# A change to a kernel

A Trainium2 kernel in raw Bass. Each change is traced through the code before it is run; then its result is given, and at the end why.

## The inputs

From the reference program:

~~~python
kernel_name = 'mk_xattn_ffn_d4_seqx_r4_b090d6'
~~~

The reference program's inputs, by name, type and shape:

~~~text
x: float32 [2, 1024, 256]
ctx_1024: float32 [2, 77, 256]
fside_Bx16xSxS2_0: float32 [2, 16, 1024, 77]
mask_Bx1xS2_ik0: int32 [2, 1, 77]
mask_Bx1xSxS2_bf0: bool [2, 1, 1024, 77]
L0_xattn_Wq: float32 [1024, 256]
L0_xattn_bq: float32 [1024]
L0_xattn_Wk: float32 [1024, 256]
L0_xattn_bk: float32 [1024]
L0_xattn_Wv: float32 [1024, 256]
L0_xattn_bv: float32 [1024]
L0_xattn_Wo: float32 [256, 1024]
L0_xattn_bo: float32 [256]
L0_ffn_W_in: float32 [256, 1024]
L0_ffn_b_in: float32 [1024]
L0_ffn_W_out: float32 [1024, 256]
L0_ffn_b_out: float32 [256]
L1_xattn_Wq: float32 [256, 256]
L1_xattn_Wk: float32 [256, 256]
L1_xattn_Wv: float32 [256, 256]
L1_xattn_Wo: float32 [256, 256]
L1_xattn_W1: float32 [1024, 256]
L1_xattn_b1: float32 [1024]
L1_xattn_W2: float32 [256, 1024]
L1_xattn_b2: float32 [256]
L1_xattn_g1: float32 [256]
L1_xattn_be1: float32 [256]
L1_xattn_g2: float32 [256]
L1_xattn_be2: float32 [256]
L1_ffn_ln1_g: float32 [256]
L1_ffn_ln1_b: float32 [256]
L1_ffn_w_qkv: float32 [256, 768]
L1_ffn_b_qkv: float32 [768]
L1_ffn_w_o: float32 [256, 256]
L1_ffn_b_o: float32 [256]
L1_ffn_ln2_g: float32 [256]
L1_ffn_ln2_b: float32 [256]
L1_ffn_gate_w: float32 [256, 8]
L1_ffn_gate_b: float32 [8]
L1_ffn_W1: float32 [8, 256, 1024]
L1_ffn_b1: float32 [8, 1024]
L1_ffn_W2: float32 [8, 1024, 256]
L1_ffn_b2: float32 [8, 256]
L2_ffn_Wg: float32 [256, 8]
L2_ffn_bg: float32 [8]
L2_ffn_W1: float32 [8, 256, 1024]
L2_ffn_b1: float32 [8, 1024]
L2_ffn_W2: float32 [8, 1024, 256]
L2_ffn_b2: float32 [8, 256]
L3_xattn_wq: float32 [256, 256]
L3_xattn_bq: float32 [256]
L3_xattn_wk: float32 [256, 256]
L3_xattn_bk: float32 [256]
L3_xattn_wv: float32 [256, 256]
L3_xattn_bv: float32 [256]
L3_xattn_wo: float32 [256, 256]
L3_xattn_bo: float32 [256]
L3_ffn_Wr: float32 [256, 8]
L3_ffn_br: float32 [8]
L3_ffn_W1: float32 [8, 256, 1024]
L3_ffn_W2: float32 [8, 1024, 256]
~~~

## The kernel

This version passes the check below. Parts that the changes do not touch are left out, as marked.

~~~python
from contextlib import ExitStack, nullcontext
import concourse.bass as bass
from concourse import mybir
ALU = mybir.AluOpType
ACT = mybir.ActivationFunctionType
F32 = mybir.dt.float32
BF16 = mybir.dt.bfloat16
F16 = mybir.dt.float16
I32 = mybir.dt.int32
U8 = mybir.dt.uint8
AX = mybir.AxisListType.X
P = 128
BATCH, SEQ, D = 2, 1024, 256
TOK = BATCH * SEQ
NT = TOK // P
KD = D // P
KEYS = 77
MAIN = 64
REST = KEYS - MAIN
HEADS, DK = 16, 16
FF = 1024
FB = FF // P
EXPERTS = 8
CH = 512
NCH = TOK // CH
ROW = D + EXPERTS
PLACES = (EXPERTS * NT + 2) * P
RING = 4
EPS = 1e-5
NEG = -1e9
SEM_RANGES = (range(130, 175), range(175, 220))
LONG_SEMS = 220
EXPERT_BASE = 98272
ROUND = 12582912.0
class Core:
    def __init__(self, nc, ctx, dram):
        self.nc, self.dram = nc, dram
        sb = lambda name, shape, dt=F32: ctx.enter_context(nc.sbuf_tensor(name, shape, dt))
        self.x = sb("x_resid", [P, NT, D])
        self.rows = sb("x_norm", [P, NT, ROW])
        self.xn = self.rows[:, :, 0:D]
        self.xnT = sb("x_normT", [P, KD, TOK])
        self.ctxT = sb("ctxT_sb", [P, KD, BATCH * KEYS])
        self.ident = sb("ident", [P, P])
        self.stats, self.moments, self.rstd = sb("stats", [P, NT, 6]), sb("moments", [P, NT, 2]), sb("rstd", [P, NT])
        self.half = sb("minus_half", [P, 1])
        self.ps = ctx.enter_context(nc.psum_tensor("banks", [P, 8, CH], F32))
        self.side, self.taken, self.long = 0, 0, LONG_SEMS
        self.arrivals = {}
        self.expert_in = [self.lasting_semaphore(f"expert_in{v}") for v in range(4)]
        self.stream_stored, self.stores = self.lasting_semaphore("stream_stored"), 0
        self.reloaded, self.reloads = [self.lasting_semaphore(f"reloaded{g}") for g in range(NCH)], 0
    def lasting_semaphore(self, name):
        self.long += 1
        return self.nc.alloc_semaphore(name=name, num=self.long - 1)
    def arrival_counter(self, name):
        if name not in self.arrivals:
            self.arrivals[name] = [self.lasting_semaphore(f"{name}_in"), 0]
        return self.arrivals[name]
    def keep_busy(self, pe, bank, times):
        for _ in range(times):
            pe.matmul(self.ps[:, bank, 0:2 * P], self.ident[:], self.ident[:].unsqueeze(1).broadcast_to([P, 2, P]), start=True, stop=True)
    def store_stream(self, sp, stream, g):
        own = slice(4 * g, 4 * g + 4)
        sp.dma_start(stream.rearrange("(t p) d -> p t d", p=P)[:, own], self.x[:, own]).then_inc(self.stream_stored, 16)
        self.stores += 16
    def semaphore(self, ctx, name):
        s = self.nc.alloc_semaphore(name=name, num=SEM_RANGES[self.side][self.taken])
# ... lines 69 to 78 stand in the diff
    nc, dram = core.nc, core.dram
    core.inputs_in = core.lasting_semaphore("inputs_in")
    nc.sync.dma_start(core.x[:], dram["x"].rearrange("b (t p) d -> p (b t) d", p=P)).then_inc(core.inputs_in, 16)
    nc.sync.dma_start(core.ident[:], dram["identity"]).then_inc(core.inputs_in, 16)
    nc.sync.dma_start(core.ctxT[:], dram["ctxT"].rearrange("(k p) n -> p k n", p=P)).then_inc(core.inputs_in, 16)
class Loads:
    def __init__(self, core, ctx, name, counter=None):
        self.core, self.ctx, self.name = core, ctx, name
        self.counter, self.total, self.target = core.arrival_counter(counter or name), 0, None
        self.arrived = self.counter[0]
        self.at = {}
    def place(self, n, shape, dt=F32):
        self.at[n] = self.ctx.enter_context(self.core.nc.sbuf_tensor(f"{self.name}_{n}", shape, dt))
        self.total += 16
    def place_at(self, n, ap):
        self.at[n] = ap
        self.total += 16
    def fetch(self, eng, n, source):
        if self.target is None:
            self.counter[1] += self.total
            self.target = self.counter[1]
        eng.dma_start(self.at[n][:], source).then_inc(self.arrived, 16)
    def wait(self, eng):
        eng.wait_ge(self.arrived, self.target)
    def __getitem__(self, n):
        return self.at[n]
def layer_norm(core, name, src, dst, dstT=None, affineT=None, gain=None, shift=None, first=False, fetch=None, arrivals=None):
    nc = core.nc
    with ExitStack() as ctx:
        sb = lambda n, shape, dt=F32: ctx.enter_context(nc.sbuf_tensor(f"{name}_{n}", shape, dt))
        sem = lambda n: core.semaphore(ctx, f"{name}_{n}")
        stats, moments = sb("stats", [P, NT, 6]), sb("moments", [P, NT, 2])
        std, rstd = sb("std", [P, NT]), sb("rstd", [P, NT])
        stats_done, moments_done, std_done, rstd_done = sem("stats"), sem("moments"), sem("std"), sem("rstd")
        tile_normed, transposed, evacuated, gains_in = sem("normed"), sem("transposed"), sem("evac"), sem("gains")
        affine_done = sem("affine")
        if affineT is not None:
            gT, sT = affineT["gain"], affineT["shift"]
        if gain is not None:
            g_bc, s_bc = sb("gain", [P, D]), sb("shift", [P, D])
        block = core.stage(ctx)
        @block.sync
        def _(sp):
            if fetch is not None:
                fetch(sp)
            if gain is not None:
                sp.dma_start(g_bc[:], bcast(gain, P)).then_inc(gains_in, 16)
                sp.dma_start(s_bc[:], bcast(shift, P)).then_inc(gains_in, 16)
                sp.wait_ge(gains_in, 32)
        def evacuate(eng, is_act, g, k):
            out, in_ = dstT[:, k, g * CH:(g + 1) * CH], core.ps[:, 2 * g + k, :]
            if affineT is not None:
                if is_act:
                    return eng.activation(out, in_, ACT.Identity, bias=sT[:, k:k + 1], scale=gT[:, k:k + 1])
                return eng.tensor_scalar(out, in_, gT[:, k:k + 1], sT[:, k:k + 1], ALU.mult, ALU.add)
            return eng.copy(out, in_) if is_act else eng.tensor_copy(out, in_)
        @block.vector
        def _(dve):
            if first:
                dve.wait_ge(core.inputs_in, 48)
            for t in range(NT):
                if arrivals is not None and t % 4 == 0:
                    dve.wait_ge(arrivals[t // 4], 16 * core.reloads)
                dve.bn_stats(stats[:, t, :], src[:, t, :]).then_inc(stats_done, 1)
            for t in range(NT):
                dve.wait_ge(stats_done, t + 1)
                dve.bn_aggr(moments[:, t, :], stats[:, t, :]).then_inc(moments_done, 1)
            dve.wait_ge(moments_done, NT)
# ... lines 147 to 187 left out
def transpose_tokens(core, name, src, dstT):
    nc = core.nc
    with ExitStack() as ctx:
        transposed = core.semaphore(ctx, f"{name}_transposed")
        evacuated = core.semaphore(ctx, f"{name}_evac")
        block = core.stage(ctx)
# ... lines 194 to 211 left out
class RoutingConstants:
    def __init__(self, core, ctx):
        self.core, self.dram, self.loads = core, core.dram, Loads(core, ctx, "route")
        sb = lambda n, shape, dt=F32: ctx.enter_context(core.nc.sbuf_tensor(f"route_{n}", shape, dt))
# ... lines 216 to 219 left out
        self.ones, self.before, self.lanes = sb("ones", [P, P], BF16), sb("before_b", [P, P], BF16), sb("lanes", [P, P], F16)
# ... lines 221 to 223 left out
    def place_passing(self, ctx):
        sb = lambda n, shape: ctx.enter_context(self.core.nc.sbuf_tensor(f"route_{n}", shape, F32))
        self.loads.place_at("before", sb("before", [P, P]))
# ... lines 227 to 242 left out
        pool.tensor_copy(self.before[:], self.loads["before"][:]).then_inc(made, 1)
# ... lines 244 to 253 left out
class RoutedParams:
    def __init__(self, core, ctx, name, counter, gate_w, gate_b, b1=None, b2=None, affine=None):
        self.core, self.name, self.loads = core, name, Loads(core, ctx, f"{name}p", counter)
# ... lines 257 to 265 left out
        if b2 is not None:
            place("b2", [P, EXPERTS * D // P])
            sb = lambda n, shape, dt: ctx.enter_context(core.nc.sbuf_tensor(f"{name}_{n}", shape, dt))
# ... lines 269 to 302 left out
class Experts:
    def __init__(self, core, name, layer, w1, w2):
        self.core, self.name, self.w1_from, self.w2_from, self.base = core, name, w1, w2, 64 * layer
# ... lines 306 to 309 left out
    def keep(self, ctx, until):
        more = until - self.kept
        ctx.enter_context(self.core.nc.sbuf_tensor(f"{self.name}_kept{until}", [P, more, 2, KD * FF], F32, side="right"))
# ... lines 313 to 341 left out
class QuantisedWeights:
    def __init__(self, core, ctx):
        self.dram = core.dram
        sb = lambda n, shape, dt=F32: ctx.enter_context(core.nc.sbuf_tensor(f"qw_{n}", shape, dt))
# ... lines 346 to 359 left out
def query_softmax_attention(core, w, quant, route):
# ... lines 361 to 363 left out
    with ExitStack() as ctx:
        sb = lambda n, shape, dt=F32: ctx.enter_context(nc.sbuf_tensor(f"a0_{n}", shape, dt))
        sem = lambda n: core.semaphore(ctx, f"a0_{n}")
# ... lines 367 to 380 left out
        block = core.stage(ctx)
# ... lines 382 to 513 left out
def quantised_ffn(core, quant, fetch):
    nc, dram, ps = core.nc, core.dram, core.ps
    x, xn, xnT = core.x, core.xn, core.xnT
    with ExitStack() as ctx:
        sb = lambda n, shape, dt=F32: ctx.enter_context(nc.sbuf_tensor(f"q_{n}", shape, dt))
        sem = lambda n: core.semaphore(ctx, f"q_{n}")
# ... lines 520 to 534 left out
        block = core.stage(ctx)
# ... lines 536 to 670 left out
    def __init__(self, core, ctx, name, counter, wqT, wkT, wvT, woT, mask=None, bq=None, bk=None, bv=None, bo=None):
# ... lines 672 to 678 left out
        place("head_of", [P, 8])
        place("rest_of", [8 * REST, 8])
        if self.biased:
            place("bq", [P, KD])
            place("bk", [P, KD])
            place("bv", [P, D])
            place("bo", [P, D])
        if mask is not None:
            place("mask", [P, NT, KEYS], U8)
    def fetch(self, sp):
        fetch = self.loads.fetch
        fetch(sp, "wk", self.wkT.rearrange("(k p) d -> p k d", p=P))
        fetch(sp, "wv", self.wvT.rearrange("(k p) d -> p k d", p=P))
        fetch(sp, "head_of", self.dram["head_of"])
        fetch(sp, "rest_of", self.dram["rest_of"])
        if self.biased:
            fetch(sp, "bk", self.bk)
            fetch(sp, "bv", bcast(self.bv, P))
            fetch(sp, "bq", self.bq)
        fetch(sp, "wq", self.wqT.rearrange("(k p) d -> p k d", p=P))
        if self.mask is not None:
            fetch(sp, "mask", self.mask.rearrange("(t p) k -> p t k", p=P))
        fetch(sp, "wo", self.woT.rearrange("(k p) d -> p k d", p=P))
        if self.biased:
            fetch(sp, "bo", bcast(self.bo, P))
    def wait(self, eng):
        self.loads.wait(eng)
    def __getitem__(self, n):
        return self.loads[n]
def headed_cross_attention(core, name, w, out, bias=None, arrivals=None, fetch=None, stream=None, experts=None, early=0):
    nc, dram, ps = core.nc, core.dram, core.ps
    x, xn, xnT = core.x, core.xn, core.xnT
    W = BATCH * KEYS
    HW = 4 * KEYS
    QUADS, QROWS = 4, 2 * DK
    with ExitStack() as ctx:
        sb = lambda n, shape, dt=F32: ctx.enter_context(nc.sbuf_tensor(f"{name}_{n}", shape, dt))
        sem = lambda n: core.semaphore(ctx, f"{name}_{n}")
        head_of, quarter_of = w["head_of"], sb("quarter_of", [P, 2])
        qT = sb("qT", [P, KD, TOK])
        kbd = sb("kbd", [P, BATCH, KD, 2, KEYS])
        ctx_main, ctx_rest = sb("ctx_main", [P, KD, BATCH, 2, MAIN]), sb("ctx_rest", [P, KD, BATCH, 8, REST])
        v_main, v_rest = sb("v_main", [P, BATCH, 8, 2, DK]), sb("v_rest", [8 * REST, BATCH, 2, 8, DK])
        rest_of = w["rest_of"]
        s = sb("s", [P, 2, HEADS, KEYS])
        mx = sb("mx", [P, 2, HEADS])
        e, halves = sb("e", [P, 2, HEADS * KEYS]), sb("halves", [P, 2, HEADS, MAIN // 2])
        main_of = lambda t: e[:, t % 2, 0:HEADS * MAIN].rearrange("p (h k) -> p h k", k=MAIN)
        rest_part = lambda t: e[:, t % 2, HEADS * MAIN:HEADS * KEYS].rearrange("p (h k) -> p h k", k=REST)
        halved, rT_sb, rsT = sem("halved"), sem("rT_sb"), sb("rsT", [P, 2, KD * P])
        pT = sb("pT", [P, 2, 10, P])
        sums, rs, oT = sb("sums", [P, 2, HEADS]), sb("rs", [P, 2, HEADS, DK]), sb("oT", [P, 2, KD, P])
        rs_one, rs_wide = sb("rs_one", [P, 2, HEADS]), sem("rs_wide")
        if bias is not None:
            bt = sb("bt", [P, 3, HEADS, KEYS])
        else:
            mt, bt = w["mask"], sb("bt", [P, NT, KEYS])
        projection_bias = w.biased
        if projection_bias:
            bqT, bkT, bv_bc = w["bq"], w["bk"], w["bv"]
        bias_in = [sem(f"bias{i}") for i in range(3)]
        q_mm, q_sb, kv_mm, kbd_done, v_sb, zeros_done, ctx_done = (
            sem("q_mm"), sem("q_sb"), sem("kv_mm"), sem("kbd"), sem("v_sb"), sem("zeros"), sem("ctx"))
        stats, moments, rstd, half = core.stats, core.moments, core.rstd, core.half
        warm = sb("warm", [P, 1])
        stats_done, moments_done, eps_done, rstd_done, normed, xT_mm, xT_act, xT_dve, biased, v_raw, v_summed, out_stats = (
            sem(n) for n in ("stats", "moments", "eps", "rstd", "normed", "xT_mm", "xT_act", "xT_dve", "biased", "v_raw", "v_summed", "out_stats"))
# ... lines 746 to 752 stand in the diff
                fetch(sp)
                for g in range(NCH):
                    sp.wait_ge(arrivals[g], 16 * core.reloads)
                for e in range(early):
                    experts.fetch(sp, e)
                for g in range(NCH):
                    sp.wait_ge(y_sb, 4 * g + 4)
                    core.store_stream(sp, stream, g)
            else:
                for t in range(NT):
                    if t == 3:
                        fetch(sp)
                    if t >= 3:
                        sp.wait_ge(s_sb, t - 2)
                    sp.dma_start(bt[:, t % 3, :, :], bias[t]).then_inc(bias_in[t % 3], 16)
        @block.gpsimd
        def _(pool):
            by_batch = core.ctxT[:].rearrange("p k (b n) -> p k b n", b=BATCH)
            for k in range(KD):
                pool.tensor_copy(ctx_main[:, k], by_batch[:, k, :, 0:MAIN].unsqueeze(2).broadcast_to([P, BATCH, 2, MAIN])).then_inc(ctx_done, 1)
                pool.tensor_copy(ctx_rest[:, k], by_batch[:, k, :, MAIN:KEYS].unsqueeze(2).broadcast_to([P, BATCH, 8, REST])).then_inc(ctx_done, 1)
            pool.memset(v_main[:], 0.0).then_inc(zeros_done, 1)
            pool.wait_ge(zeros_done, 1)
            if arrivals is not None:
                for g in range(NCH):
                    own = slice(4 * g, 4 * g + 4)
                    pool.wait_ge(moments_done, 4 * g + 4)
                    pool.tensor_scalar(rstd[:, own], moments[:, own, 1], EPS, None, ALU.add).then_inc(eps_done, 1)
                    pool.wait_ge(eps_done, g + 1)
                    pool.tensor_tensor(rstd[:, own], rstd[:, own], half[:].broadcast_to([P, 4]), ALU.pow).then_inc(rstd_done, 1)
                pool.wait_ge(rstd_done, NCH)
            w.wait(pool)
            for b in range(BATCH):
                pool.wait_ge(v_raw, 3 * b + 3)
                if b:
                    pool.wait_ge(v_sb, 3 if projection_bias else 1)
                if projection_bias:
                    for h in range(2):
                        rows = slice(h * MAIN, (h + 1) * MAIN)
                        own = v_main[rows, b, :, h, :]
                        pool.tensor_tensor(own, own, bv_bc[rows].rearrange("p (j h d) -> p j h d", h=2, d=DK)[:, :, h, :], ALU.add).then_inc(v_sb, 1)
                        pool.wait_ge(v_sb, 3 * b + h + 1)
                    own = v_rest[:, b].rearrange("p g h d -> p (g h d)")
                    pool.tensor_tensor(own, own, bv_bc[0:8 * REST], ALU.add).then_inc(v_summed, 1)
                    pool.wait_ge(v_summed, b + 1)
                own = v_rest[:, b]
                pool.tensor_tensor(own, own, rest_of[:].unsqueeze(1).unsqueeze(3).broadcast_to([8 * REST, 2, 8, DK]), ALU.mult).then_inc(v_sb, 1)
            if projection_bias:
                pool.wait_ge(normed, NT)
                pool.wait_ge(v_sb, 3 * BATCH)
                pool.tensor_tensor(out[:], out[:], w["bo"][:].unsqueeze(1).broadcast_to([P, NT, D]), ALU.add).then_inc(biased, 1)
            def below_maximum(t):
                pool.wait_ge(max_done, t + 1)
                own = s[:, t % 2, :, :]
                pool.tensor_tensor(own, own, mx[:, t % 2, :].unsqueeze(2).broadcast_to([P, HEADS, KEYS]), ALU.subtract).then_inc(s_ready, 1)
            def row_sums(t):
                pool.wait_ge(exp_done, t + 1)
                if t >= 2:
                    pool.wait_ge(sums_done, t - 1)
                h, main = halves[:, t % 2], main_of(t)
                pool.tensor_tensor(h, main[:, :, 0:MAIN // 2], main[:, :, MAIN // 2:MAIN], ALU.add).then_inc(halved, 1)
                pool.wait_ge(halved, 3 * t + 1)
                pool.tensor_tensor(h[:, :, 0:MAIN // 4], h[:, :, 0:MAIN // 4], h[:, :, MAIN // 4:MAIN // 2], ALU.add).then_inc(halved, 1)
                pool.wait_ge(halved, 3 * t + 2)
                pool.tensor_tensor(h[:, :, 0:REST], h[:, :, 0:REST], rest_part(t), ALU.add).then_inc(halved, 1)
            below_maximum(0)
            for t in range(NT):
# ... lines 820 to 825 stand in the diff
                    pool.wait_ge(out_moments, 4 * g + 4)
# ... lines 827 to 832 stand in the diff
            def link(ins):
                count[0] += 1
                ins.then_inc(chain, 1)
                dve.wait_ge(chain, count[0])
            def block_keys():
                w.wait(dve)
                link(dve.tensor_reduce(quarter_of[:], head_of[:].rearrange("p (j h) -> p h j", h=2), AX, ALU.max))
                link(dve.tensor_scalar(quarter_of[:], quarter_of[:], DK ** -0.5, None, ALU.mult))
                dve.wait_ge(kv_mm, 1)
                for k in range(KD):
                    keys = ps[:, k, 0:W].rearrange("p (b n) -> p b n", b=BATCH)
                    for h in range(2):
                        if projection_bias:
                            dve.tensor_scalar(kbd[:, :, k, h, :], keys, bkT[:, k:k + 1], quarter_of[:, h:h + 1], ALU.add, ALU.mult).then_inc(kbd_done, 1)
                        else:
                            dve.tensor_scalar(kbd[:, :, k, h, :], keys, quarter_of[:, h:h + 1], None, ALU.mult).then_inc(kbd_done, 1)
            def limits():
                if bias is None:
                    link(dve.tensor_scalar(bt[:], mt[:], -3e38, 3e38, ALU.mult, ALU.add))
                    link(dve.scalar_tensor_tensor(bt[:], mt[:], NEG, bt[:], ALU.mult, ALU.add))
            def normed_tokens(g):
                if arrivals is not None:
                    dve.wait_ge(rstd_done, g + 1)
                for t in range(4 * g, 4 * g + 4):
                    dve.tensor_scalar(xn[:, t, :], x[:, t, :], moments[:, t, 0:1], rstd[:, t:t + 1], ALU.subtract, ALU.mult).then_inc(normed, 1)
            def tokens_turned(g):
                dve.wait_ge(xT_mm, 2 * g + 2)
                dve.tensor_copy(xnT[:, 1, g * CH:(g + 1) * CH], ps[:, 5, :]).then_inc(xT_dve, 1)
            def statistics(g):
                for t in range(4 * g, 4 * g + 4):
                    if t % 4 == 0:
                        dve.wait_ge(arrivals[g], 16 * core.reloads)
                    dve.bn_stats(stats[:, t, :], x[:, t, :]).then_inc(stats_done, 1)
                for t in range(4 * g, 4 * g + 4):
                    dve.wait_ge(stats_done, t + 1)
                    dve.bn_aggr(moments[:, t, :], stats[:, t, :]).then_inc(moments_done, 1)
            def scores(t):
                i = t % 2
                dve.wait_ge(s_mm, t + 1)
                if t >= 2:
                    dve.wait_ge(exp_done, t - 1)
                if bias is not None:
                    dve.wait_ge(bias_in[t % 3], 16 * (t // 3 + 1))
                    by_quad = lambda v: v.rearrange("p (k r h) n -> p r k (h n)", k=KD, r=QUADS)
                    ins = dve.tensor_tensor(by_quad(s[:, i, :, :]), ps[:, 0:QUADS, 0:HW].rearrange("p r (k c) -> p r k c", k=KD),
                                            by_quad(bt[:, t % 3, :, :]), ALU.add)
                else:
                    for k in range(KD):
                        half = s[:, i, 8 * k:8 * k + 8, :].rearrange("p (r h) n -> p r h n", r=QUADS)
                        raw = ps[:, 0:QUADS, k * 2 * KEYS:(k + 1) * 2 * KEYS].rearrange("p r (h n) -> p r h n", h=2)
                        ins = dve.tensor_tensor(half, raw, bt[:, t, :].unsqueeze(1).unsqueeze(1).broadcast_to([P, QUADS, 2, KEYS]), ALU.min)
                ins.then_inc(s_sb, 1)
            def maxima(t):
                dve.wait_ge(s_sb, t + 1)
                dve.tensor_reduce(mx[:, t % 2, :], s[:, t % 2, :, :], AX, ALU.max).then_inc(max_done, 1)
            def reciprocals(t):
                dve.wait_ge(halved, 3 * t + 3)
                dve.tensor_reduce(sums[:, t % 2, :], halves[:, t % 2, :, 0:MAIN // 4], AX, ALU.add).then_inc(sums_done, 1)
                dve.wait_ge(sums_done, t + 1)
                if t >= 2:
                    dve.wait_ge(rs_wide, t - 1)
                dve.reciprocal(rs_one[:, t % 2, :], sums[:, t % 2, :]).then_inc(rs_done, 1)
            def normalise(t):
                dve.wait_ge(o_mm, t + 1)
                dve.wait_ge(rT_sb, t + 1)
                if t >= 2:
                    dve.wait_ge(y_mm, t - 1)
                dve.tensor_tensor(oT[:, t % 2].rearrange("p k n -> p (k n)"), ps[:, 6, 0:KD * P], rsT[:, t % 2, :], ALU.mult).then_inc(oT_sb, 1)
# ... lines 901 to 950 left out
        def _(act):
# ... lines 952 to 980 left out
            def exponential(t):
                act.wait_ge(s_ready, t + 1)
                if t >= 2:
                    act.wait_ge(pT_mm, 3 * (t - 1))
                    act.wait_ge(halved, 3 * (t - 1))
# ... lines 986 to 1080 left out
            pe.wait_ge(kbd_done, 2 * KD)
            pe.wait_ge(v_raw, 3 * BATCH)
            scores(0)
            turn_tokens(3)
            queries(2)
            scores(1)
            queries(3)
            pe.wait_ge(q_sb, KD * NCH)
            pe.wait_ge(v_sb, (3 if projection_bias else 1) * BATCH)
            for t in range(NT):
                i = t % 2
                if t + 2 < NT:
                    scores(t + 2)
                if t:
                    turn_reciprocals(t - 1)
                pe.wait_ge(exp_done, t + 1)
                for q in range(3):
                    n = 3 * t + q
                    if n >= 2:
                        pe.wait_ge(pT_sb, n - 1)
                    for j in range(4 if q else 2):
                        if q:
                            rows, at = P, (4 * (q - 1) + j) * P
                        else:
                            rows, at = 8 * REST, HEADS * MAIN + j * 8 * REST
                        mm = pe.transpose(ps[0:rows, 4 + n % 2, j * P:(j + 1) * P], e[:, i, at:at + rows], core.ident[:])
                    mm.then_inc(pT_mm, 1)
                if t:
                    project(t - 1)
                if t:
                    pe.wait_ge(oT_sb, t)
                for g in range(KD):
                    pe.wait_ge(pT_sb, 3 * t + 2 + g)
                    for q in range(QUADS):
                        pe.matmul(ps[q * QROWS:(q + 1) * QROWS, 6, g * P:(g + 1) * P], v_main[:, t // 8, 4 * g + q].rearrange("p h d -> p (h d)"),
                                  pT[:, i, 4 * g + q, :], start=True, stop=False)
                    mm = pe.matmul(ps[:, 6, g * P:(g + 1) * P], v_rest[:, t // 8, g].rearrange("p h d -> p (h d)"), pT[0:8 * REST, i, 8 + g, :],
                                   start=False, stop=True)
                mm.then_inc(o_mm, 1)
            turn_reciprocals(NT - 1)
            project(NT - 1)
class PlainAttentionInputs:
    def __init__(self, core, ctx):
        self.dram, self.loads = core.dram, Loads(core, ctx, "a2", "a0v")
        self.loads.place("ctx", [KEYS, BATCH, D])
        self.loads.place("mask", [P, BATCH, KEYS], I32)
    def fetch(self, sp):
        self.loads.fetch(sp, "ctx", self.dram["ctx"].rearrange("b k d -> k b d"))
        self.loads.fetch(sp, "mask", bcast(self.dram["mask_ik"], P))
    def wait(self, eng):
        self.loads.wait(eng)
    def __getitem__(self, n):
        return self.loads[n]
def plain_cross_attention(core, inputs, params, stream, experts, early):
    nc, dram, ps = core.nc, core.dram, core.ps
    x, xn, xnT = core.x, core.xn, core.xnT
    with ExitStack() as ctx:
        sb = lambda n, shape, dt=F32: ctx.enter_context(nc.sbuf_tensor(f"a2_{n}", shape, dt))
        sem = lambda n: core.semaphore(ctx, f"a2_{n}")
        ctx_sb, mi = inputs["ctx"], inputs["mask"]
        mf, warm = sb("mf", [P, BATCH, KEYS]), sb("warm", [P, 1])
        s, p = sb("s", [P, NT, KEYS]), sb("p", [P, NT, KEYS])
        mx, below, sums, rs = sb("mx", [P, NT]), sb("below", [P, NT]), sb("sums", [P, NT]), sb("rs", [P, NT])
        pT = sb("pT", [KEYS, NT, P])
        shares = sb("shares", [P, 4, D])
        stats, moments, rstd, half = core.stats, core.moments, core.rstd, core.half
        b2_split, b2_moved, masked, stats_done, moments_done, eps_done, rstd_done, normed, xT_mm, xT_sb = (
# ... lines 1148 to 1154 stand in the diff
            inputs.fetch(sp)
            params.fetch(sp)
            params.store_parts(sp, b2_split, b2_moved)
            params.load_parts(sp, b2_split, b2_moved)
            for g in range(NCH):
                sp.wait_ge(core.reloaded[g], 16 * core.reloads)
            for e in range(early):
                experts.fetch(sp, e)
            for g in range(NCH):
                sp.wait_ge(joined, 3 * g + 3)
                sp.wait_ge(y_sb, g + 1)
                core.store_stream(sp, stream, g)
            sp.wait_ge(b2_moved, 32)
        @block.gpsimd
        def _(pool):
            for g in range(NCH):
                own = slice(4 * g, 4 * g + 4)
                pool.wait_ge(moments_done, 4 * g + 4)
                pool.tensor_scalar(rstd[:, own], moments[:, own, 1], EPS, None, ALU.add).then_inc(eps_done, 1)
                pool.wait_ge(eps_done, g + 1)
                pool.tensor_tensor(rstd[:, own], rstd[:, own], half[:].broadcast_to([P, 4]), ALU.pow).then_inc(rstd_done, 1)
            params.split_output_bias(pool, b2_split)
            for g in range(NCH):
                for j in range(3):
                    n = 3 * g + j
                    pool.wait_ge(share_sb, n + 1)
                    pool.tensor_tensor(x[:, 4 * g + j, :], x[:, 4 * g + j, :], shares[:, n % 4, :], ALU.add).then_inc(joined, 1)
        @block.tensor
        def _(pe):
            def turn_tokens(g):
                pe.wait_ge(normed, 4 * g + 4)
                if g:
                    pe.wait_ge(xT_sb, KD * g)
                for k in range(KD):
                    for j in range(4):
                        mm = pe.transpose(ps[:, T_BANKS[k], j * P:(j + 1) * P], xn[:, 4 * g + j, k * P:(k + 1) * P], core.ident[:])
                    mm.then_inc(xT_mm, 1)
            def scores(g):
                pe.wait_ge(xT_sb, KD * g + KD)
                if g:
                    pe.wait_ge(s_ready, g)
                for t in range(4 * g, 4 * g + 4):
                    for k in range(KD):
                        mm = pe.matmul(ps[:, S_BANK, t % 4 * KEYS:(t % 4 + 1) * KEYS], xnT[:, k, t * P:(t + 1) * P],
                                       core.ctxT[:, k, t // 8 * KEYS:(t // 8 + 1) * KEYS], start=(k == 0), stop=(k == KD - 1))
                mm.then_inc(s_mm, 1)
            def turn_shares(g):
                pe.wait_ge(exp_done, 4 * g + 4)
                if g:
                    pe.wait_ge(pT_sb, g)
                for j in range(4):
                    mm = pe.transpose(ps[0:KEYS, P_BANK, j * P:(j + 1) * P], p[:, 4 * g + j, :], core.ident[:])
                mm.then_inc(pT_mm, 1)
            def values(g):
                pe.wait_ge(pT_sb, g + 1)
                for j in range(4):
                    t = 4 * g + j
                    if g and j == 3:
                        pe.wait_ge(y_sb, g)
                    elif g:
                        pe.wait_ge(share_sb, 3 * g - 2 + j)
                    pe.matmul(ps[:, Y_BANKS[j], 0:D], pT[:, t, :], ctx_sb[:, t // 8, :], start=True, stop=True).then_inc(y_mm, 1)
            core.keep_busy(pe, T_BANKS[0], 12)
            turn_tokens(0)
            core.keep_busy(pe, Y_BANKS[0], 1)
            scores(0)
            turn_tokens(1)
            core.keep_busy(pe, Y_BANKS[0], 1)
# ... lines 1223 to 1374 left out
def feed_forward_between_norms(core, name, w, after, func):
    nc, ps = core.nc, core.ps
    x, xn, xnT = core.x, core.xn, core.xnT
    with ExitStack() as ctx:
        sb = lambda n, shape, dt=F32: ctx.enter_context(nc.sbuf_tensor(f"{name}_{n}", shape, dt))
        sem = lambda n: core.semaphore(ctx, f"{name}_{n}")
# ... lines 1381 to 1391 left out
        out_stats, out_moments, out_rstd, centred_done, x_done = sem("out_stats"), sem("out_moments"), sem("out_rstd"), sem("centred"), sem("x")
# ... lines 1393 to 1397 left out
        block = core.stage(ctx)
# ... lines 1399 to 1490 left out
        def _(pool):
# ... lines 1492 to 1505 left out
            for t in range(NT + 2):
                if t < NT:
                    inverse_deviation(t, moments, rstd, out_moments, out_eps, out_rstd)
# ... lines 1509 to 1513 left out
        def _(dve):
# ... lines 1515 to 1531 left out
            for t in range(NT + 5):
# ... lines 1533 to 1554 left out
                if has(b):
                    dve.wait_ge(out_rstd, b + 1)
# ... lines 1557 to 1580 left out
def routed_layer(core, name, kind, src, stream, func, params, route, experts, fetched, ready, last=False):
    nc, dram, ps = core.nc, core.dram, core.ps
    x, xn, xnT = core.x, core.xn, core.xnT
    table = dram["scratch_rows"][0:TOK + 1, :]
    local = kind == "threshold"
    G = {"top2": 2, "threshold": EXPERTS, "top1": 1}[kind]
    S = min(G * NT + EXPERTS, EXPERTS * NT)
    W = NT if local else S
    COLS = G * W if local else W
    with ExitStack() as ctx:
        sb = lambda n, shape, dt=F32: ctx.enter_context(nc.sbuf_tensor(f"{name}_{n}", shape, dt))
        sem = lambda n: core.semaphore(ctx, f"{name}_{n}")
        experts.keep(ctx, EXPERTS)
        slot_of = lambda e: e * -1 + (EXPERTS - 1)
        biased, affine = params.b1_from is not None, params.affine is not None
        b1_sb = params["b1"] if biased else None
        wg_sb, bg_sb, wide_gate = params["wg"], params["bg"], sb("wide_gate", [P, KD, 32])
        rank, counting, earlier = route.rank, route.counting, route.earlier
        if affine:
            g_sb, s_sb = params["gain"], params["shift"]
        moments, rstd, half = core.moments, core.rstd, core.half
        ones_b, before_b, lanes_b, tokens = route.ones, route.before, route.lanes, route.tokens
        tiles_b = route.marked_tiles[:] if local else route.tiles[:, 0:W]
        if not local:
            m1, m2, r1, e2 = (sb(n, [P, NT]) for n in ("m1", "m2", "r1", "e2"))
        chosen = sb("chosen", [P, NT + 1, EXPERTS], BF16)
        tiles_of, start, ends = sb("tiles_of", [P, EXPERTS]), sb("start", [P, EXPERTS]), sb("ends", [P, EXPERTS])
        tile_at, lane_at = sb("tile_at", [P, G, NT], F16), sb("lane_at", [P, G, NT], F16)
        ids = sb("ids", [P, COLS + 4], I32)
        ends_of, room_of = sb("ends_of", [P, 1]), sb("room_of", [P, 1])
        lf = sb("lf", [1, 1])
        expert, column, last_pair_sb = sb("expert", [1, S + 2], I32), sb("column", [1, S + 4], I32), sb("last_pair", [1, 1], I32)
        rows, rowsT = sb("rows", [P, RING, ROW]), sb("rowsT", [P, 2, KD, P])
        hT, y = sb("hT", [P, 2, FB, P]), sb("y", [P, RING, D])
        weight, row_ids, bias = sb("weight", [P, RING]), sb("row_ids", [P, 2 * RING], I32), sb("bias", [P, 2, FB])
        opened, warm = sb("opened", [P, 1]), sb("warm", [P, 1])
        early = rows[:].rearrange("p v d -> p (v d)")
        lg, picks, slot = (early[:, a * NT * EXPERTS:b * NT * EXPERTS] for a, b in ((0, 1), (1, 3), (3, 4)))
        lg, slot = (v.rearrange("p (t e) -> p t e", e=EXPERTS) for v in (lg, slot))
        picks = picks.rearrange("p (g t e) -> p g t e", g=2, e=EXPERTS)
        t1, t2 = picks[:, 0], picks[:, 1]
        place, quot, by_mask = (early[:, a:a + n] for a, n in ((512, G * NT), (640, G * NT), (768, EXPERTS * EXPERTS)))
        place, quot = (v.rearrange("p (g t) -> p g t", t=NT) for v in (place, quot))
        by_mask = by_mask.rearrange("p (a b) -> p a b", a=EXPERTS)
        by_expert = early[:, 912:912 + EXPERTS]
        turned = rowsT[:].rearrange("p u k n -> p (u k n)")
        reached = turned[0:EXPERTS - 1, 0:S + 2]
        w8 = core.rows[:, :, D:D + EXPERTS]
        halfs = lambda v: v.bitcast(F16)
        lane_hits = halfs(xnT[:, 0, :]).rearrange("p (u n t) -> p u n t", u=2, t=NT)
        lanes_wide = halfs(xnT[:, 1, 0:P * NT // 2]).rearrange("p (n t) -> p n t", t=NT)
        tiles_wide = halfs(xnT[:, 1, P * NT // 2:(P + W) * NT // 2]).rearrange("p (w t) -> p w t", t=NT)
        tile_hits = halfs(y[:].rearrange("p v d -> p (v d)"))[:, 0:G * NT * W].rearrange("p (g w t) -> p g w t", g=G, t=NT)
        tokens_at = halfs(hT[:].rearrange("p u f n -> p (u f n)"))[:, 0:G * NT * W].rearrange("p (g w t) -> p g w t", g=G, t=NT)
        w1_tile = xnT[:].rearrange("p u (k f) -> p u k f", k=KD)
        eps_done, rstd_done, tile_normed, gate_wide = sem("eps"), sem("rstd"), sem("normed"), sem("gate_wide")
        transposed, evac_act, evac_dve = sem("transposed"), sem("evac_act"), sem("evac_dve")
        stored, made, x_in = sem("stored"), sem("made"), core.reloaded
        logits_sb, logits_mm, wide, ends_known, pairs_done, where_mm, where_done = (
            sem(n) for n in ("logits_sb", "logits_mm", "wide", "ends_known", "pairs", "where_mm", "where"))
        core.reloads += not last
        experts_ready = sem("experts_ready")
        g_mm, chain, act_in, act_out, w_done, chosen_done, rank_mm = (
            sem("g_mm"), sem("chain"), sem("act_in"), sem("act_out"), sem("w"), sem("chosen"), sem("rank_mm"))
        parts_done, lanes_done, table_mm, ids_done = sem("parts"), sem("lanes"), sem("table_mm"), sem("ids")
        ids_in, ids_seen, tail_in, y_free, y_taken, acc_in = (
            sem("ids_in"), sem("ids_seen"), sem("tail"), sem("y_free"), sem("y_taken"), sem("acc_in"))
        row_free = sem("row_free")
        rT_mm, rT_sb, h_mm, hT_sb, y_mm, y_sb, w1_in = (
# ... lines 1650 to 1656 stand in the diff
        turns_before = lambda g, own: sum(((c, k) in DVE_TURNS) == own for c in range(g + 1) for k in range(KD))
        STORED = 16 * (NCH + 1)
        PAIRS = 4
        def each_pair(eng, last_pair, step, finish=None):
            with eng.Fori(0, S // 2 // PAIRS) as g:
                with eng.If(g * PAIRS <= last_pair):
                    for q in range(PAIRS):
                        step(g * PAIRS + q, q)
                    if finish is not None:
                        with eng.If(last_pair < g * PAIRS + PAIRS):
                            finish()
        def each_tile(eng, step):
            last_pair = eng.value_load(last_pair_sb[:], min_val=0, max_val=S // 2 - 1)
            def pair(i, q):
                with eng.If(i <= last_pair):
                    for u in range(2):
                        step(i * 2 + u, u, 2 * q + u, i, last_pair)
            each_pair(eng, last_pair, pair)
            return last_pair
        @block.sync
        def _(sp):
            def arrived(e):
                experts.landed(sp, e)
                sp.sem_inc(experts_ready, 1)
            for g in range(NCH):
                sp.wait_ge(tile_normed, 4 * g + 4)
                sp.dma_start(table[g * CH:(g + 1) * CH, 0:D].rearrange("(t p) d -> p t d", p=P), xn[:, 4 * g:4 * g + 4]).then_inc(stored, 16)
            for e in range(fetched):
                arrived(e)
            for v in range(2):
                sp.wait_ge(rows_in[v], 16)
            for e in range(fetched, fetched + 2):
                experts.fetch(sp, e)
            for e in range(fetched, EXPERTS):
                arrived(e)
                if e + 2 < EXPERTS:
                    experts.fetch(sp, e + 2)
            sp.wait_ge(acc_in, 1)
            if not last:
                for g in range(NCH):
                    own = slice(4 * g, 4 * g + 4)
                    sp.dma_start(x[:, own], stream.rearrange("(t p) d -> p t d", p=P)[:, own]).then_inc(x_in[g], 16)
        @block.gpsimd
        def _(pool):
            for g in range(ready, NCH):
                own = slice(4 * g, 4 * g + 4)
                pool.tensor_scalar(rstd[:, own], moments[:, own, 1], EPS, None, ALU.add).then_inc(eps_done, 1)
                pool.wait_ge(eps_done, g - ready + 1)
                pool.tensor_tensor(rstd[:, own], rstd[:, own], half[:].broadcast_to([P, 4]), ALU.pow).then_inc(rstd_done, 1)
            pool.memset(wide_gate[:], 0.0).then_inc(gate_wide, 1)
            pool.wait_ge(gate_wide, 1)
            params.wait(pool)
            pool.tensor_copy(wide_gate[:, :, 0:EXPERTS], wg_sb[:]).then_inc(gate_wide, 1)
            pool.memset(chosen[:, NT, :], 0.0).then_inc(made, 1)
            pool.tensor_copy(ids[:, COLS:COLS + 3], route.pad_id[:].broadcast_to([P, 3])).then_inc(made, 1)
            pool.dma_start(opened[:], dram["lane"]).then_inc(y_out, 16)
            pool.wait_ge(ends_known, 1)
            pool.tensor_scalar(lf[:], ends[0:1, EXPERTS - 1:EXPERTS], 0.5, -0.75, ALU.mult, ALU.add).then_inc(pairs_done, 1)
            pool.wait_ge(pairs_done, 1)
            pool.tensor_scalar(lf[:], lf[:], ROUND, ROUND, ALU.add, ALU.subtract).then_inc(pairs_done, 1)
            pool.wait_ge(pairs_done, 2)
            pool.tensor_scalar(lf[:], lf[:], 0.0, None, ALU.max).then_inc(pairs_done, 1)
            pool.wait_ge(pairs_done, 3)
            pool.tensor_copy(last_pair_sb[:], lf[:]).then_inc(pairs_done, 1)
            def gather(s, w):
                if local:
                    at = pool.value_load(column[0:1, bass.ds(s, 1)], min_val=0, max_val=COLS + 1)
# ... lines 1724 to 2077 left out
def self_attention(core, w, acc, params, stream, experts, early, kept):
# ... lines 2079 to 2081 left out
    with ExitStack() as ctx:
        sb = lambda n, shape, dt=F32: ctx.enter_context(nc.sbuf_tensor(f"sa_{n}", shape, dt))
        sem = lambda n: core.semaphore(ctx, f"sa_{n}")
# ... lines 2085 to 2106 left out
        with ExitStack() as c2:
            sb2 = lambda n, shape, dt=F32: c2.enter_context(nc.sbuf_tensor(f"sp_{n}", shape, dt))
# ... lines 2109 to 2122 left out
            block = core.stage(c2)
# ... lines 2124 to 2276 left out
        with ExitStack() as c3:
            sb3 = lambda n, shape, dt=F32: c3.enter_context(nc.sbuf_tensor(f"sh_{n}", shape, dt))
# ... lines 2279 to 2288 left out
            block = core.stage(c3)
# ... lines 2290 to 2508 left out
def token_projection(core, name, w, acc, stream):
    nc, ps = core.nc, core.ps
    with ExitStack() as ctx:
# ... lines 2512 to 2514 left out
        block = core.stage(ctx)
# ... lines 2516 to 2564 left out
        core = Core(nc, ctx, dram)
# ... lines 2566 to 2689 left out
~~~

## The check

Each version is built for the chip and then run in the instruction-level simulator with its race detector on. The run must end, and the outputs must be finite and agree with the reference within bounds. A version can fail by a data race, a semaphore race, a deadlock, NaN or inf, wrong values, a read of memory that it has not written, or a refusal by the build. The simulator fills memory that was never written with NaN and refuses most reads of bytes that still belong to an earlier tile.

## Change 1, to the kernel above

~~~diff
--- before.py
+++ after.py
@@ -69,10 +69,10 @@
         ctx.callback(self.nc.release_semaphore, s)
         self.taken += 1
         return s
-    def stage(self, ctx):
+    def stage(self, ctx, gpsimd_done=False):
         self.side, self.taken = 1 - self.side, 0
         self.nc.gpsimd.sem_clear(SEM_RANGES[self.side])
-        return ctx.enter_context(self.nc.Block())
+        return ctx.enter_context(self.nc.Block(no_gpsimd_drain=gpsimd_done))
 def bcast(ap, n):
     return ap.unsqueeze(0).broadcast_to([n] + list(ap.shape))
 def load_inputs(core):
@@ -746,7 +746,7 @@
         out_moments, out_eps, out_rstd = sem("out_moments"), sem("out_eps"), sem("out_rstd")
         s_mm, s_sb, chain, max_done, s_ready, exp_done, pT_mm, pT_sb, sums_done, rs_done, rT_mm, o_mm, oT_sb, y_mm, y_sb = (
             sem(x) for x in ("s_mm", "s_sb", "chain", "max", "s_ready", "exp", "pT_mm", "pT_sb", "sums", "rs", "rT_mm", "o_mm", "oT_sb", "y_mm", "y_sb"))
-        block = core.stage(ctx)
+        block = core.stage(ctx, gpsimd_done=True)
         @block.sync
         def _(sp):
             if bias is None:
@@ -820,6 +820,7 @@
                 if t + 1 < NT:
                     below_maximum(t + 1)
                 row_sums(t)
+            pool.wait_ge(halved, 3 * NT)
             if arrivals is not None:
                 for g in range(NCH - 1):
                     own = slice(4 * g, 4 * g + 4)
@@ -827,6 +828,7 @@
                     pool.tensor_scalar(rstd[:, own], moments[:, own, 1], EPS, None, ALU.add).then_inc(out_eps, 1)
                     pool.wait_ge(out_eps, g + 1)
                     pool.tensor_tensor(rstd[:, own], rstd[:, own], half[:].broadcast_to([P, 4]), ALU.pow).then_inc(out_rstd, 1)
+                pool.wait_ge(out_rstd, NCH - 1)
         @block.vector
         def _(dve):
             count = [0]
@@ -1148,7 +1150,7 @@
             sem(n) for n in ("b2_split", "b2_moved", "masked", "stats", "moments", "eps", "rstd", "normed", "xT_mm", "xT_sb"))
         s_mm, s_ready, max_done, below_done, exp_done, rs_done, pT_mm, pT_sb, y_mm, y_sb, share_sb, joined, out_stats, out_moments = (
             sem(n) for n in ("s_mm", "s_ready", "max", "below", "exp", "rs", "pT_mm", "pT_sb", "y_mm", "y_sb", "share", "joined", "out_stats", "out_moments"))
-        block = core.stage(ctx)
+        block = core.stage(ctx, gpsimd_done=True)
         T_BANKS, S_BANK, P_BANK, Y_BANKS = (0, 1), 2, 3, (4, 5, 6, 7)
         @block.sync
         def _(sp):
@@ -1650,7 +1652,7 @@
             sem(n) for n in ("rT_mm", "rT_sb", "h_mm", "hT_sb", "y_mm", "y_sb", "w1_in"))
         y_out = core.lasting_semaphore(f"{name}_y_out")
         rows_in = [core.lasting_semaphore(f"{name}_rows_in{v}") for v in range(RING)]
-        block = core.stage(ctx)
+        block = core.stage(ctx, gpsimd_done=True)
         R_BANK, H_BANK, Y_BANK, RANK_BANK, TABLE_BANK = (0, 7), (1, 3), (5, 6), 5, 6
         GATE_BANK, TURNED_BANK, WHERE_BANK, SPARE_BANK, COLUMN_AT = 0, 2, 7, 4, CH // 2
         DVE_TURNS = ((2, 1), (3, 1))
~~~

### Trace

1. Hunks in order.
- `stage` gains `gpsimd_done` and passes it to `nc.Block(no_gpsimd_drain=...)`.
- `headed_cross_attention` opens its block with the flag.
- Pool there gains `pool.wait_ge(halved, 3 * NT)` after the token loop.
- Pool there also gains `pool.wait_ge(out_rstd, NCH - 1)` under `arrivals is not None`.
- `plain_cross_attention` sets the flag.
- `routed_layer` sets the flag.
No buffer, bank, shape or index changes.

2. What rested on the drain. `stage` flips `side`, then Pool issues `sem_clear` on the other range (130..174 or 175..219). That range served the previous block. The Trainium skill's PSUM page says a sequencer instruction waits only for dispatch of earlier engine instructions, not for their completion. So without a drain, every Pool compute instruction of the ended block needs its increment, or that of a later Pool compute instruction, met by a wait somewhere before the block end. Otherwise its late increment meets the clear, and its write meets a new tensor in reused SBUF.

3. Headed attention, early Pool work. `zeros_done` is awaited at 1. With `arrivals`, `eps_done` is awaited at g+1 for g=0..3, and `rstd_done` at NCH=4. `v_sb` with bias counts 3 per batch; Pool and PE await 6. Without bias it is 1 per batch, and PE awaits 2. `v_summed` is awaited at b+1. `ctx_done` gets 4 increments and `biased` 1; their waits lie in left-out lines, but both guard data that later matmuls and residual work need.

4. Headed attention, token loop. Does `below_maximum(15)` finish? Its `s_ready` increment makes 16, and `act.wait_ge(s_ready, t + 1)` at t=15 needs 16. Does `row_sums` finish? t=0 gives 3, t=7 gives 24, t=15 gives 48. The last trip itself waits only for 3*15+2=47, so the third add is open on Pool. The new wait asks for 3*16=48, exactly the total. DVE's `reciprocals(15)` also asks for 48. Only Pool increments `halved` in the printed lines, and all 48 are issued before the wait, so it neither hangs nor exceeds the count.

5. Could the new wait block a partner? The third add at t=15 depends on `exp_done` 16, already awaited by Pool, and on `sums_done` 14, which DVE issues after `halved` 42. Nothing DVE or ACT does for those depends on Pool work after the wait. No cycle.

6. The `out_rstd` wait. The loop runs g=0,1,2, giving 3 increments; NCH-1=3. The last `pow` for g=2 had no wait on Pool before, and now has one. `out_eps` is awaited at 1,2,3. Could another engine increment `out_rstd` for group 3? Lines 901 to 950 are left out, so this cannot be settled. An increment made only after consuming Pool's third would be harmless. With `arrivals` None no such increments come from Pool and the wait is absent.

7. Plain attention. `eps_done` is awaited to 4. `rstd_done` feeds the normalisation, whose wait is in the left-out part. `split_output_bias` increments `b2_split`; SP's `store_parts` takes that semaphore, and SP ends on `b2_moved` 32. The last Pool work is the joins, n=0..11: `joined` reaches 12, and SP at g=3 waits for 3*3+3=12. SP then stores the stream. The tail is closed by SP's arrival at the block end.

8. Routed layer, printed Pool work. `eps_done` is awaited at each g-ready+1. `gate_wide` is awaited at 1, and its second increment precedes the gate matmuls. `made` marks the zero row of `chosen` and the padding ids, both consumed by ranking and gathers. `pairs_done` 1, 2, 3 are awaited by Pool; the fourth publishes `last_pair_sb`, which `each_tile` loads. `y_out` and `rows_in` are lasting semaphores at 220 and above, outside the cleared ranges.

9. Routed tail. SP does `sp.wait_ge(acc_in, 1)` before reloading `x` from `stream`, or before ending when `last`. That reload needs the accumulating DMAs landed, so `acc_in` stands for their completion. The DMA page of the skill makes the full semaphore count the ordering, not the queue. Lines 1724 to 2077 hold the final Pool waits and cannot be checked; a Pool compute increment there with no wait on it or on a later Pool compute increment would race the next clear.

10. Weighing. The riskiest change in printed code is Pool's final `pow` into `rstd` with its `out_rstd` increment, against the next `sem_clear`; the new wait at 3 closes it. The joins are closed by `joined` 12 and the half sums by `halved` 48. The remaining risk is an unawaited increment in the routed tail, a semaphore race. The printed lines forecast a pass.

Verdict before the run: it passes the check (chance of passing: 77 in 100).

### Result

The version passed the check. It also gave the right result on a Trainium2 chip.

## Why change 1 passed

A near version failed with a semaphore race:

~~~text
SemaphoreRace: Pool (I-18898) clears semaphore 157:a3_out_rstd from 3 to 0 but is not ordered after these increments of it, which may then land after it:
  Pool (I-17312) (incremented it to 3)
~~~

From that version to this one:

~~~diff
--- before.py
+++ after.py
@@ -821,4 +821,5 @@
                     below_maximum(t + 1)
                 row_sums(t)
+            pool.wait_ge(halved, 3 * NT)
             if arrivals is not None:
                 for g in range(NCH - 1):
@@ -828,4 +829,5 @@
                     pool.wait_ge(out_eps, g + 1)
                     pool.tensor_tensor(rstd[:, own], rstd[:, own], half[:].broadcast_to([P, 4]), ALU.pow).then_inc(out_rstd, 1)
+                pool.wait_ge(out_rstd, NCH - 1)
         @block.vector
         def _(dve):
~~~

The place most likely to break was the Pool tail of `headed_cross_attention`. With `no_gpsimd_drain` set, the block end no longer makes Pool idle before the next `stage` runs `self.nc.gpsimd.sem_clear(SEM_RANGES[self.side])`, which clears the range that the block just ended used.

In the tail, g = 0, 1, 2 each issue a `pow` with `.then_inc(out_rstd, 1)`. Pool waits on `out_eps` before each `pow`, but in the near version it had no wait on the `pow` itself. The message shows the result: the Pool clear I-18898 takes `a3_out_rstd` from 3 to 0, unordered with the Pool increment I-17312 that made it 3. `pool.wait_ge(out_rstd, NCH - 1)` waits for exactly 3, so the clear follows the last increment.

The deciding rule, that a clear must be ordered after every increment even on the same engine, comes from the message. The skill's PSUM page agrees: sequencer instructions wait only for dispatch of engine work.

The message does not name `halved`. DVE's `dve.wait_ge(halved, 3 * t + 3)` already asks for 48 at t = 15, so the added `halved` wait was likely not needed for this race; that split was not run. The two hunks shown are the only differences, so the near version sets `gpsimd_done=True` in the same three blocks as here.

The trace in hindsight. Steps 2 and 6 decided it: the clear no longer has a drain before it, and the `pow` for g = 2 gains its own wait for 3. Recounted, `halved` is 48, the last Pool wait before it 47, `joined` 12, `out_rstd` 3. The message settles the doubt in step 6: the semaphore stood at 3 when cleared, so no fourth increment was seen there. Steps 3, 7, 8 and 9 rested partly on left-out lines, and step 9 inferred what `acc_in` stands for; the pass shows no race reported in those tails, without showing which line orders them.

To carry over. When the GpSimd drain at a block's end is removed and a Pool semaphore clear follows, check that the last increment of each cleared semaphore by a Pool compute instruction is covered before the clear, by a wait on it or on a later Pool compute increment or by an explicit drain, since a wait on an earlier step's semaphore does not cover it.
